# Routing stage: one-pass construction of the tile one-hots, split between the Vector and GpSimd engines

A Trainium2 kernel in raw Bass, reviewed for correctness before it was run.

## The reference

~~~python
import numpy as np
import jax
import jax.numpy as jnp
def _softmax(x, axis=-1):
    return jax.nn.softmax(x, axis=axis)
def _gelu(x):
    return jax.nn.gelu(x, approximate=True)
def _silu(x):
    return jax.nn.silu(x)
def _sigmoid(x):
    return jax.nn.sigmoid(x)
def _layernorm(x, axis=-1, eps=1e-05):
    m = jnp.mean(x, axis=axis, keepdims=True)
    v = jnp.var(x, axis=axis, keepdims=True)
    return (x - m) / jnp.sqrt(v + eps)
def _scatter_add(tgt, idx, src, axis=0):
    return tgt.at[idx].add(src)
def _segment_sum(src, seg, n):
    return jax.ops.segment_sum(src, seg, n)
kernel_name = 'mk_early_fusion_d1_tok_img1024_r4_339a4b'
def setup_inputs(seed: int=0):
    np.random.seed(seed)
    _w = jnp.asarray
    def _rec_inputs():
        import jax
        import jax.numpy as jnp
        _rk = jax.random.key(seed)
        x = -0.00016672 + 0.999947 * jax.random.normal(jax.random.fold_in(_rk, 1), (64, 3, 96, 96), jnp.float32)
        txt = 0.00140885 + 1.4139 * jax.random.normal(jax.random.fold_in(_rk, 2), (64, 32, 256), jnp.float32)
        return (x, txt)
    x, txt = _rec_inputs()
    def _L0_tok_setup():
        import jax, jax.numpy as jnp
        import numpy as np
        B, C, H, W = (64, 3, 96, 96)
        P = 16
        NP = H // P * (W // P)
        PD = C * P * P
        ED = 256
        NCLS = 1
        def _layernorm(x, g, b, eps=1e-05):
            mu = jnp.mean(x, axis=-1, keepdims=True)
            var = jnp.mean(jnp.square(x - mu), axis=-1, keepdims=True)
            return (x - mu) * jax.lax.rsqrt(var + eps) * g + b
        key = jax.random.key(seed)
        ks = jax.random.split(key, 8)
        x = jax.random.normal(ks[0], (B, C, H, W), dtype=jnp.float32)
        ln1_g = jnp.ones((PD,), jnp.float32)
        ln1_b = jnp.zeros((PD,), jnp.float32)
        W_proj = jax.random.normal(ks[1], (PD, ED), jnp.float32) / np.sqrt(PD)
        b_proj = jnp.zeros((ED,), jnp.float32)
        ln2_g = jnp.ones((ED,), jnp.float32)
        ln2_b = jnp.zeros((ED,), jnp.float32)
        cls_token = jax.random.normal(ks[2], (1, NCLS, ED), jnp.float32)
        pos_emb = jax.random.normal(ks[3], (1, NP + NCLS, ED), jnp.float32)
        return {'x': x, 'ln1_g': ln1_g, 'ln1_b': ln1_b, 'W_proj': W_proj, 'b_proj': b_proj, 'ln2_g': ln2_g, 'ln2_b': ln2_b, 'cls_token': cls_token, 'pos_emb': pos_emb}
    _L0_tok_all = _L0_tok_setup()
    _L0_tok_in = {k: v for k, v in _L0_tok_all.items() if k in ('ln1_g', 'ln1_b', 'W_proj', 'b_proj', 'ln2_g', 'ln2_b', 'cls_token', 'pos_emb')}
    del _L0_tok_all
    def _L0_attn_setup():
        import jax, jax.numpy as jnp
        import numpy as np
        HIDDEN = 256
        N_HEAD = 16
        HEAD_DIM = HIDDEN // N_HEAD
        BATCH = 1
        SEQ = 1024
        THETA = 10000.0
        def _rope_cos_sin(seq_len, head_dim, dtype=jnp.float32):
            inv_freq = 1.0 / THETA ** (jnp.arange(0, head_dim, 2, dtype=dtype) / head_dim)
            t = jnp.arange(seq_len, dtype=dtype)
            freqs = jnp.outer(t, inv_freq)
            return (jnp.cos(freqs), jnp.sin(freqs))
        def _apply_rope(x, cos, sin):
            x2 = x.reshape(*x.shape[:-1], -1, 2)
            x_re, x_im = (x2[..., 0], x2[..., 1])
            c = cos[None, :, None, :]
            s = sin[None, :, None, :]
            out_re = x_re * c - x_im * s
            out_im = x_re * s + x_im * c
            out = jnp.stack([out_re, out_im], axis=-1)
            return out.reshape(x.shape)
        key = jax.random.key(seed)
        kx, kq, kk, kv = jax.random.split(key, 4)
        scale = 1.0 / np.sqrt(HIDDEN)
        return {'x': jax.random.normal(kx, (BATCH, SEQ, HIDDEN), dtype=jnp.float32), 'wq': jax.random.normal(kq, (HIDDEN, HIDDEN), dtype=jnp.float32) * scale, 'wk': jax.random.normal(kk, (HIDDEN, HIDDEN), dtype=jnp.float32) * scale, 'wv': jax.random.normal(kv, (HIDDEN, HIDDEN), dtype=jnp.float32) * scale}
    _L0_attn_all = _L0_attn_setup()
    _L0_attn_in = {k: v for k, v in _L0_attn_all.items() if k in ('wq', 'wk', 'wv')}
    del _L0_attn_all
    def _L0_ffn_setup():
        import jax, jax.numpy as jnp
        import numpy as np
        NUM_EXPERTS = 8
        TOP_K = 2
        MOE_DIM = 512
        def _moe_forward(x, moe_router, moe_w13, moe_w2):
            b, s, d = x.shape
            x_flat = x.reshape(b * s, d)
            router_logits = jnp.einsum('td,de->te', x_flat, moe_router)
            topk_logits, topk_idx = jax.lax.top_k(router_logits, TOP_K)
            topk_weights = jax.nn.softmax(topk_logits, axis=-1).astype(x.dtype)
            tokens = x_flat.shape[0]
            expert_ids = topk_idx.reshape(tokens * TOP_K)
            dispatch_weights = topk_weights.reshape(tokens * TOP_K)
            sort_idx = jnp.argsort(expert_ids, axis=0)
            token_ids = jnp.arange(tokens * TOP_K, dtype=jnp.int32) // TOP_K
            token_ids_sort = token_ids[sort_idx]
            x_sort = x_flat[token_ids_sort]
            w_sort = dispatch_weights[sort_idx].astype(x_flat.dtype)
            group_sizes = jnp.bincount(expert_ids, length=NUM_EXPERTS).astype(jnp.int32)
            w13_out = jax.lax.ragged_dot(x_sort, moe_w13, group_sizes)
            gate, up = jnp.split(w13_out, [MOE_DIM], axis=-1)
            hidden = jax.nn.silu(gate) * up
            out_dispatch = jax.lax.ragged_dot(hidden, moe_w2, group_sizes)
            out_flat = jnp.zeros_like(x_flat).at[token_ids_sort].add(out_dispatch * w_sort[:, None], mode='drop')
            return out_flat.reshape(b, s, d)
        key = jax.random.key(seed)
        k1, k2, k3, k4 = jax.random.split(key, 4)
        B, S, D = (4, 512, 256)
        x = jax.random.normal(k1, (B, S, D), dtype=jnp.float32)
        moe_router = jax.random.normal(k2, (D, NUM_EXPERTS), dtype=jnp.float32) * 0.02
        moe_w13 = jax.random.normal(k3, (NUM_EXPERTS, D, 2 * MOE_DIM), dtype=jnp.float32) * 0.02
        moe_w2 = jax.random.normal(k4, (NUM_EXPERTS, MOE_DIM, D), dtype=jnp.float32) * 0.02
        return {'x': x, 'moe_router': moe_router, 'moe_w13': moe_w13, 'moe_w2': moe_w2}
    _L0_ffn_all = _L0_ffn_setup()
    _L0_ffn_in = {k: v for k, v in _L0_ffn_all.items() if k in ('moe_router', 'moe_w13', 'moe_w2')}
    del _L0_ffn_all
    return {'x': x, 'txt': txt, 'L0_tok_ln1_g': _L0_tok_in['ln1_g'], 'L0_tok_ln1_b': _L0_tok_in['ln1_b'], 'L0_tok_W_proj': _L0_tok_in['W_proj'], 'L0_tok_b_proj': _L0_tok_in['b_proj'], 'L0_tok_ln2_g': _L0_tok_in['ln2_g'], 'L0_tok_ln2_b': _L0_tok_in['ln2_b'], 'L0_tok_cls_token': _L0_tok_in['cls_token'], 'L0_tok_pos_emb': _L0_tok_in['pos_emb'], 'L0_attn_wq': _L0_attn_in['wq'], 'L0_attn_wk': _L0_attn_in['wk'], 'L0_attn_wv': _L0_attn_in['wv'], 'L0_ffn_moe_router': _L0_ffn_in['moe_router'], 'L0_ffn_moe_w13': _L0_ffn_in['moe_w13'], 'L0_ffn_moe_w2': _L0_ffn_in['moe_w2']}
def reference(x, txt, L0_tok_ln1_g, L0_tok_ln1_b, L0_tok_W_proj, L0_tok_b_proj, L0_tok_ln2_g, L0_tok_ln2_b, L0_tok_cls_token, L0_tok_pos_emb, L0_attn_wq, L0_attn_wk, L0_attn_wv, L0_ffn_moe_router, L0_ffn_moe_w13, L0_ffn_moe_w2):
    import jax
    import jax.numpy as jnp
    def _L0_tok_ref(x, ln1_g, ln1_b, W_proj, b_proj, ln2_g, ln2_b, cls_token, pos_emb):
        import jax, jax.numpy as jnp
        import numpy as np
        B, C, H, W = (64, 3, 96, 96)
        P = 16
        NP = H // P * (W // P)
        PD = C * P * P
        ED = 256
        NCLS = 1
        def _layernorm(x, g, b, eps=1e-05):
            mu = jnp.mean(x, axis=-1, keepdims=True)
            var = jnp.mean(jnp.square(x - mu), axis=-1, keepdims=True)
            return (x - mu) * jax.lax.rsqrt(var + eps) * g + b
        b = x.shape[0]
        h, w = (H // P, W // P)
        patches = x.reshape(b, C, h, P, w, P)
        patches = patches.transpose(0, 2, 4, 3, 5, 1).reshape(b, h * w, P * P * C)
        z = _layernorm(patches, ln1_g, ln1_b)
        z = jnp.einsum('bnp,pe->bne', z, W_proj) + b_proj
        z = _layernorm(z, ln2_g, ln2_b)
        cls = jnp.broadcast_to(cls_token, (b, NCLS, ED))
        z = jnp.concatenate([cls, z], axis=1)
        z = z + pos_emb
        return z
    def _L0_attn_ref(x, wq, wk, wv):
        import jax, jax.numpy as jnp
        import numpy as np
        HIDDEN = 256
        N_HEAD = 16
        HEAD_DIM = HIDDEN // N_HEAD
        BATCH = 1
        SEQ = 1024
        THETA = 10000.0
        def _rope_cos_sin(seq_len, head_dim, dtype=jnp.float32):
            inv_freq = 1.0 / THETA ** (jnp.arange(0, head_dim, 2, dtype=dtype) / head_dim)
            t = jnp.arange(seq_len, dtype=dtype)
            freqs = jnp.outer(t, inv_freq)
            return (jnp.cos(freqs), jnp.sin(freqs))
        def _apply_rope(x, cos, sin):
            x2 = x.reshape(*x.shape[:-1], -1, 2)
            x_re, x_im = (x2[..., 0], x2[..., 1])
            c = cos[None, :, None, :]
            s = sin[None, :, None, :]
            out_re = x_re * c - x_im * s
            out_im = x_re * s + x_im * c
            out = jnp.stack([out_re, out_im], axis=-1)
            return out.reshape(x.shape)
        B, S, _ = x.shape
        xq = (x @ wq.T).reshape(B, S, N_HEAD, HEAD_DIM).astype(jnp.float32)
        xk = (x @ wk.T).reshape(B, S, N_HEAD, HEAD_DIM).astype(jnp.float32)
        xv = (x @ wv.T).reshape(B, S, N_HEAD, HEAD_DIM).astype(jnp.float32)
        cos, sin = _rope_cos_sin(S, HEAD_DIM)
        q = _apply_rope(xq, cos, sin)
        k = _apply_rope(xk, cos, sin)
        scores = jnp.einsum('bqhd,bkhd->bhqk', q, k) / jnp.sqrt(jnp.asarray(HEAD_DIM, dtype=q.dtype))
        attn = jax.nn.softmax(scores, axis=-1)
        out = jnp.einsum('bhqk,bkhd->bqhd', attn, xv)
        return out.reshape(B, S, N_HEAD * HEAD_DIM)
    def _L0_ffn_ref(x, moe_router, moe_w13, moe_w2):
        import jax, jax.numpy as jnp
        import numpy as np
        NUM_EXPERTS = 8
        TOP_K = 2
        MOE_DIM = 512
        def _moe_forward(x, moe_router, moe_w13, moe_w2):
            b, s, d = x.shape
            x_flat = x.reshape(b * s, d)
            router_logits = jnp.einsum('td,de->te', x_flat, moe_router)
            topk_logits, topk_idx = jax.lax.top_k(router_logits, TOP_K)
            topk_weights = jax.nn.softmax(topk_logits, axis=-1).astype(x.dtype)
            tokens = x_flat.shape[0]
            expert_ids = topk_idx.reshape(tokens * TOP_K)
            dispatch_weights = topk_weights.reshape(tokens * TOP_K)
            sort_idx = jnp.argsort(expert_ids, axis=0)
            token_ids = jnp.arange(tokens * TOP_K, dtype=jnp.int32) // TOP_K
            token_ids_sort = token_ids[sort_idx]
            x_sort = x_flat[token_ids_sort]
            w_sort = dispatch_weights[sort_idx].astype(x_flat.dtype)
            group_sizes = jnp.bincount(expert_ids, length=NUM_EXPERTS).astype(jnp.int32)
            w13_out = jax.lax.ragged_dot(x_sort, moe_w13, group_sizes)
            gate, up = jnp.split(w13_out, [MOE_DIM], axis=-1)
            hidden = jax.nn.silu(gate) * up
            out_dispatch = jax.lax.ragged_dot(hidden, moe_w2, group_sizes)
            out_flat = jnp.zeros_like(x_flat).at[token_ids_sort].add(out_dispatch * w_sort[:, None], mode='drop')
            return out_flat.reshape(b, s, d)
        return _moe_forward(x, moe_router, moe_w13, moe_w2)
    h = _L0_tok_ref(x, L0_tok_ln1_g, L0_tok_ln1_b, L0_tok_W_proj, L0_tok_b_proj, L0_tok_ln2_g, L0_tok_ln2_b, L0_tok_cls_token, L0_tok_pos_emb)
    h = jnp.concatenate([h, txt], axis=1)
    h = h + _L0_attn_ref(_layernorm(h, axis=-1), L0_attn_wq, L0_attn_wk, L0_attn_wv)
    h = h + _L0_ffn_ref(_layernorm(h, axis=-1), L0_ffn_moe_router, L0_ffn_moe_w13, L0_ffn_moe_w2)
    return h
_drawn_inputs = setup_inputs
def setup_inputs(seed=0):
    import zlib
    import numpy as np
    out = dict(_drawn_inputs(seed))
    spreads = {'L0_tok_ln1_g': (1.0, 0.2),
     'L0_tok_ln1_b': (0.0, 0.1),
     'L0_tok_b_proj': (0.0, 0.1),
     'L0_tok_ln2_g': (1.0, 0.2),
     'L0_tok_ln2_b': (0.0, 0.1)}
    factors = {'L0_ffn_moe_router': 5.618, 'L0_ffn_moe_w13': 4.814, 'L0_ffn_moe_w2': 4.801}
    for name, (base, spread) in spreads.items():
        noise = np.random.default_rng([zlib.crc32(name.encode()), seed]).standard_normal(out[name].shape)
        drawn = base * np.exp(spread * noise) if base else spread * noise
        out[name] = jnp.asarray(drawn.astype(out[name].dtype))
    for name, factor in factors.items():
        out[name] = (out[name] * factor).astype(out[name].dtype)
    return out
~~~

## The kernel before

This version passed the check below.

Parts that the change does not touch are left out, as marked.

~~~python
from contextlib import ExitStack
import numpy as np
import concourse.bass as bass
from concourse import mybir
BATCH, CHANNELS, IMAGE, PATCH = 64, 3, 96, 16
GRID = IMAGE // PATCH
PATCHES = GRID * GRID
DIM, TEXT = 256, 32
SEQ = 1 + PATCHES + TEXT
TOKENS = BATCH * SEQ
PATCH_DIM = CHANNELS * PATCH * PATCH
HEADS, HEAD_DIM = 16, 16
EXPERTS, HIDDEN, TOP_K = 8, 512, 2
EPS = 1e-5
P = 128
NT = BATCH * PATCHES // P
KT = PATCH_DIM // P
KD = DIM // P
KH = HIDDEN // P
PAD = 32
CH = HEADS * PAD // P
TILES_MOE = (TOKENS * TOP_K + EXPERTS * (P - 1)) // P
SPARE = P
BANK = 512
W_EXPERT = KD * 2 * HIDDEN + KH * DIM
G = -(-TOKENS // P)
RING = 6 * SEQ
O_RING = 3 * P
V_RING, VB_RING = 3, 4
W_CHUNK = 512
CHUNKS = EXPERTS * W_EXPERT // W_CHUNK
PART = 1024
PARTS = EXPERTS * W_EXPERT // PART
PART_BUFS = 3
POS = 160
TXT_FIRST = 8
LAST_STEP = BATCH + 5
CHUNK_FROM = 17
def build(nc, patches, txt, ln1_g, ln1_b, w_proj, b_proj, ln2_g, ln2_b, cls_token, pos_emb,
# ... lines 40 to 42 left out
    ALU, ACT, AX = mybir.AluOpType, mybir.ActivationFunctionType, mybir.AxisListType
    ctx = ExitStack()
    with ctx:
        def sb(name, shape, dt=fp32):
            return ctx.enter_context(nc.sbuf_tensor(name, shape, dt))
        def sem(name):
            return ctx.enter_context(nc.semaphore(name))
        pos_rows = nc.dram_tensor("pos_rows", (POS, DIM), fp32).ap()
        h_rows = nc.dram_tensor("h_rows", (TOKENS, DIM), fp32).ap()
        xn_rows = nc.dram_tensor("xn_rows", (TOKENS + SPARE, DIM + EXPERTS), fp32).ap()
        bank = [ctx.enter_context(nc.psum_tensor(f"bank{i}", [P, BANK], fp32)) for i in range(4, 8)]
        quad = ctx.enter_context(nc.psum_tensor("quad", [P, 4, BANK], fp32))
# ... lines 55 to 69 left out
        def front():
            with ExitStack() as st:
                def tb(name, shape, dt=fp32):
                    return st.enter_context(nc.sbuf_tensor(name, shape, dt))
# ... lines 74 to 135 left out
                PJ = {first[g] - 3: g for g in range(G)}
                BT = {back[g]: g for g in range(G)}
# ... lines 138 to 148 left out
                ZM = {k: n for n, k in enumerate(mm_step)}
                START = mm_step[0] - 3
# ... lines 151 to 154 left out
                SCALE_STEP = START + 3 + PARTS
# ... lines 156 to 184 left out
                ORDER = [(c, j) for c in range(2) for j in range(2)]
# ... lines 186 to 188 left out
                with nc.Block() as block:
                    @block.sync
                    def _(sp):
# ... lines 192 to 195 left out
                        sp.dma_start(b1[:, :], ln1_b).then_inc(s["consts_in"], 16)
                        sp.dma_start(bp[:, :], b_proj[None, :].broadcast_to([P, DIM])).then_inc(s["bias_in"], 16)
                        sp.dma_start(xt[1][:, :], patches[P:2 * P, :]).then_inc(x_in[1], 16)
                        sp.dma_start(gain[:, :], ln2_g[None, :].broadcast_to([P, DIM])).then_inc(s["gain_in"], 16)
                        sp.dma_start(wqkv_sb, wqkv).then_inc(s["qkv_in"], 16)
                        sp.dma_start(rope_sb[:, :, :, :], rope).then_inc(s["rope_in"], 16)
# ... lines 202 to 273 left out
                    def _(pool):
# ... lines 275 to 277 left out
                        pool.dma_start(pos_sb[:, :, :], pos_emb.rearrange("(a p) d -> p a d", a=2)).then_inc(s["pos_in"], 16)
                        pool.dma_start(beta[:, :], ln2_b[None, :].broadcast_to([POS // 2, DIM])).then_inc(s["pos_in"], 16)
                        pool.dma_start(cls_sb[:, :], cls_token.broadcast_to([BATCH, DIM])).then_inc(s["cls_in"], 16)
                        pool.dma_start(cls_pos[:, :], cls_place.broadcast_to([BATCH, DIM])).then_inc(s["cls_in"], 16)
                        by_batch = h_rows.rearrange("(b p) d -> b p d", p=SEQ)
                        pool.dma_start(by_batch[0:TXT_FIRST, 1 + PATCHES:, :], txt[0:TXT_FIRST, :, :]).then_inc(txt_in[0], 16)
# ... lines 284 to 302 left out
                        pool.wait_ge(s["spare_zero"], 1)
                        pool.dma_start(xn_rows[TOKENS:TOKENS + SPARE, :], zero_tile[:, :]).then_inc(spare_stored, 16)
                        pool.dma_start(out[TOKENS:TOKENS + SPARE, :], zero_tile[:, 0:DIM]).then_inc(spare_stored, 16)
                        def rstd(ve, mv, rs, n, eps, signal):
                            nc.gpsimd.tensor_scalar(ve, mv, EPS, None, ALU.add).then_inc(eps, 1)
# ... lines 308 to 310 left out
                        def step(t):
# ... lines 312 to 362 left out
                            if t - 1 in ZM:
# ... lines 364 to 367 left out
                                if n >= 2:
                                    pool.wait_ge(z_stored[n % 2], 16 * z_count[n - 2])
                                nc.gpsimd.tensor_tensor(zout[n % 2][:, :], zn[:, :], gain[:, :], ALU.mult).then_inc(s["zg_ready"], 1)
                                pool.wait_ge(s["zg_ready"], n + 1)
                                pool.wait_ge(shift_in[n % 2], 16 * (n // 2 + 1))
# ... lines 373 to 381 left out
                    def _(dve):
                        steps = [0]
                        def then(ins):
                            steps[0] += 1
                            ins.then_inc(s["scale_step"], 1)
                            dve.wait_ge(s["scale_step"], steps[0])
                        def scales(col):
                            one = slice(col, col + 1)
                            then(nc.vector.tensor_scalar(peak[:, one], peak[:, one], 2.0 ** -20, 2.0 ** 40, ALU.max, ALU.min))
# ... lines 391 to 396 left out
                        for k in range(KT):
                            nc.vector.tensor_scalar(wg[:, k, :], wp[:, k, :], g1[:, k:k + 1], None, ALU.mult).then_inc(s["wg_ready"], 1)
                        for k in range(KT):
                            nc.vector.tensor_scalar(b1_wide[:, k, :], ones[:, :], b1[:, k:k + 1], None, ALU.mult).then_inc(s["wide_ready"], 1)
                        nc.vector.tensor_reduce(parity[:, :], idt[:, :].rearrange("p (a two k) -> p two a k", two=2, k=HEAD_DIM),
                                                AX.XY, ALU.add).then_inc(s["parity_set"], 1)
                        nc.vector.tensor_reduce(pick_col[:, :], idt[:, :].rearrange("p (g j) -> p j g", g=4)[:, 0:4, :], AX.X, ALU.add).then_inc(s["sel_col"], 1)
                        dve.wait_ge(s["sel_col"], 1)
                        nc.vector.tensor_copy(sel[:, :, :], pick_col[:, :, None].broadcast_to([P, 4, SEQ])).then_inc(s["sel_set"], 1)
                        dve.wait_ge(s["col_mm"], 1)
                        dve.wait_ge(s["wg_ready"], KT)
                        nc.vector.tensor_tensor(wc[:, :, :], wg, b4[:, None, 0:DIM].broadcast_to([P, KT, DIM]), ALU.subtract).then_inc(s["wc_ready"], 1)
                        dve.wait_ge(s["bias_mm"], 1)
                        dve.wait_ge(s["bias_in"], 16)
                        nc.vector.tensor_tensor(bias[:, :], b5[:, 0:DIM], bp[:, :], ALU.add).then_inc(s["bias_ready"], 1)
                        def qkv_scale():
                            dve.wait_ge(s["peak_ready"], 1)
                            scales(0)
                            dve.wait_ge(s["rope_in"], 16)
                            nc.vector.tensor_scalar(rope_sb[:, :, :, :], rope_sb[:, :, :, :], unscale[:, 0:1], None, ALU.mult).then_inc(s["rope_scaled"], 1)
                            nc.vector.tensor_scalar(wqkv_hi[:, :, :], wqkv_sb, scale[:, 0:1], None, ALU.mult).then_inc(s["qkv_hi"], 1)
                            dve.wait_ge(s["qkv_hi"], 1)
                            nc.vector.scalar_tensor_tensor(out=wqkv_lo[:, :, :], in0=wqkv_sb, scalar=scale[:, 0:1], in1=wqkv_hi[:, :, :],
                                                           op0=ALU.mult, op1=ALU.subtract).then_inc(s["qkv_lo"], 1)
                            dve.wait_ge(s["rope_scaled"], 1)
                        def weight_scale():
# ... lines 423 to 427 left out
                            then(nc.vector.tensor_scalar(y_scale[:, :], unscale[:, 1:2], unscale[:, 1:2], 2.0 ** 29, ALU.mult, ALU.mult))
                            nc.vector.tensor_scalar(y_scale[:, :], y_scale[:, :], unscale[:, 1:2], None, ALU.mult).then_inc(s["scales_ready"], 1)
                            dve.wait_ge(s["scales_ready"], 1)
                        def step(t):
# ... lines 432 to 441 left out
                            if t - 1 in PJ:
# ... lines 443 to 448 left out
                                nc.vector.tensor_tensor(rot[0:r, :, :, :], b4[0:r, :].rearrange("p (n d) -> p n d", d=HEAD_DIM)[:, None, :, :].broadcast_to([r, 2, 2 * HEADS, HEAD_DIM]),
                                                        rope_sb[0:r, g, :, None, :].broadcast_to([r, 2, 2 * HEADS, HEAD_DIM]), ALU.mult).then_inc(s["rot_ready"], 1)
                                dve.wait_ge(s["rot_ready"], g + 1)
                                if g >= 1:
# ... lines 453 to 456 left out
                            if t - 1 in ZM:
# ... lines 458 to 462 left out
                                nc.vector.scalar_tensor_tensor(out=z[:, :], in0=b4[:, 0:DIM], scalar=rs1[n % 2][:, :], in1=bias[:, :],
                                                               op0=ALU.mult, op1=ALU.add).then_inc(s["z_ready"], 1)
                            if t + 1 in PJ:
                                g = PJ[t + 1]
# ... lines 467 to 515 left out
                            if t in BT:
# ... lines 517 to 526 left out
                                nc.vector.tensor_tensor(att[0:r, :].rearrange("p (n d) -> p n d", d=HEAD_DIM), o[:, :, 0:HEAD_DIM],
                                                        denom[0:r, :, None].broadcast_to([r, HEADS, HEAD_DIM]), ALU.mult).then_inc(s["att_ready"], 1)
                            if t + 2 in PJ:
                                g = PJ[t + 2]
# ... lines 531 to 535 left out
                                nc.vector.tensor_scalar(xn[g % 2][0:r, :], h[g % 2][0:r, :], mv3[g % 2][0:r, 0:1], rs3[g % 2][0:r, :],
                                                        ALU.subtract, ALU.mult).then_inc(s["xn_ready"], 1)
                            if t - 1 in BT:
                                g = BT[t - 1]
# ... lines 540 to 545 left out
                                nc.vector.tensor_scalar(xn2[g % 2][0:r, :], h2[g % 2][0:r, :], mv4[g % 2][0:r, 0:1], rs4[g % 2][0:r, :],
                                                        ALU.subtract, ALU.mult).then_inc(s["xn2_ready"], 1)
                            if t - 1 in ZM:
                                n = ZM[t - 1]
                                dve.wait_ge(s["rstd2"], n + 1)
                                dve.wait_ge(s["mv2_ready"], n + 1)
                                if n >= 1:
                                    dve.wait_ge(s["zg_ready"], n)
                                nc.vector.tensor_scalar(zn[:, :], z[:, :], mv2[:, 0:1], rs2[:, :], ALU.subtract, ALU.mult).then_inc(s["zn_ready"], 1)
                            if t == START:
                                dve.wait_ge(s["qkv_in"], 16)
# ... lines 557 to 566 left out
                            for n in chunk_step.get(t, ()):
# ... lines 568 to 574 left out
                                nc.vector.scalar_tensor_tensor(out=w_lo[:, cols], in0=w_raw[n % 2][:, :], scalar=scale[:, 1:2], in1=w_hi[:, cols],
                                                               op0=ALU.mult, op1=ALU.subtract).then_inc(s["w_lo_ready"], 1)
                        each(step)
                    @block.scalar
# ... lines 579 to 664 left out
                    def _(pe):
# ... lines 666 to 697 left out
                        def step(t):
# ... lines 699 to 704 left out
                            if 0 <= b < BATCH:
# ... lines 706 to 708 left out
                                at = SEQ * b % RING
                                high = slice(2 * at + 1, 2 * (at + SEQ), 2)
                                for j, (c, odd) in enumerate(ORDER):
                                    for g in range(4):
                                        band = slice(PAD * g, PAD * (g + 1))
                                        to = nc.tensor.matmul(quad[0:SEQ, g, j * SEQ:(j + 1) * SEQ], upper(qT)[band, c, high],
                                                              upper((kE, kO)[odd])[band, c, high], start=True, stop=True)
# ... lines 716 to 752 left out
                            if 0 <= b < BATCH:
# ... lines 754 to 760 left out
                                for j, (c, odd) in enumerate(ORDER):
                                    for g in range(4):
                                        band = slice(PAD * g, PAD * (g + 1))
                                        nc.tensor.matmul(quad[0:SEQ, g, j * SEQ:(j + 1) * SEQ], (kE, kO)[odd][band, c, at:at + SEQ],
                                                         qT[band, c, at:at + SEQ], start=True, stop=False)
                                    for g in range(4):
                                        band = slice(PAD * g, PAD * (g + 1))
                                        to = nc.tensor.matmul(quad[0:SEQ, g, j * SEQ:(j + 1) * SEQ], sel[band, j, :], nm[b % 2][band, :],
                                                              start=False, stop=True)
# ... lines 770 to 800 left out
                            if t in PJ:
# ... lines 802 to 808 left out
                                if upto(ZM, t - 1):
                                    pe.wait_ge(s["z_ready"], upto(ZM, t - 1))
                                project(b4[0:r, :], g, slice(0, 2 * DIM)).then_inc(s["qk_mm"], 1)
                                b5_free(t)
                                if upto(BT, t - 2):
                                    pe.wait_ge(s["logits_saved"], upto(BT, t - 2))
                                project(b5[0:r, 0:DIM], g, slice(2 * DIM, 3 * DIM)).then_inc(s["v_mm"], 1)
                            if t in ZM:
                                n = ZM[t]
# ... lines 818 to 823 left out
        def routing():
            with ExitStack() as st:
                def tb(name, shape, dt=fp32):
                    return st.enter_context(nc.sbuf_tensor(name, shape, dt))
                BE = [P, G, EXPERTS]
                rev = tb("rev", [P, EXPERTS])
                lanes = tb("lanes", [P, P])
                places = tb("places", [P, TILES_MOE])
                id_part = tb("id_part", [P, G])
                spare_id = tb("spare_id", [P, 1])
                best, second = tb("best", [P, G]), tb("second", [P, G])
                hit, key, rest = tb("hit", BE), tb("key", BE), tb("rest", BE)
                key_max = tb("key_max", [P, G])
                pick = [tb(f"pick{j}", BE) for j in range(2)]
                both, before = tb("both", BE, fp16), tb("before", BE)
                prefix_h, ones_h = tb("prefix_h", [P, P], fp16), tb("ones_h", [P, P], fp16)
                total = tb("total", [P, G, EXPERTS])
                scan = [tb(f"scan{j}", [P, G, EXPERTS]) for j in range(2)]
                count_i, tiles_f = tb("count_i", [P, EXPERTS], i32), tb("tiles_f", [P, EXPERTS])
                tile_end = tb("tile_end", [P, EXPERTS + 1])
                first_slot = tb("first_slot", [P, EXPERTS])
                passed = tb("passed", [P, TILES_MOE, EXPERTS])
                expert_f = tb("expert_f", [P, TILES_MOE])
                slot_f = [tb(f"slot_f{j}", [P, G]) for j in range(2)]
                slot_i = [tb(f"slot_i{j}", [P, G], i32) for j in range(2)]
                tile_i, lane_i = tb("tile_i", [P, G], i32), tb("lane_i", [P, G], i32)
                tile_f = [tb(f"tile_f{j}", [P, G]) for j in range(2)]
                lane_f = [tb(f"lane_f{j}", [P, G]) for j in range(2)]
                gap, gate = tb("gap", [P, G]), [tb(f"gate{j}", [P, G]) for j in range(2)]
                RUN = 15
                RUNS = -(-G // RUN)
                assert RUN * P <= 2 ** 11
                field = tb("field", [P, G], fp16)
                found = tb("found", [P, RUNS, TILES_MOE])
                GROUP, SLOTS = 5, 3
                LANES, TILES = [P, GROUP, P], [P, GROUP, TILES_MOE]
                at_lane = [tb(f"at_lane{j}", LANES, fp16) for j in range(SLOTS)]
                in_tile = [tb(f"in_tile{j}", TILES, fp16) for j in range(SLOTS)]
                at_tile = [tb(f"at_tile{j}", TILES, fp16) for j in range(SLOTS)]
                experts_row = tb("experts_row", [P, EXPERTS])
                weights, first_part = tb("weights", BE), tb("first_part", BE)
                weights_stored = sem("c_weights_stored")
                halves_ready, gates_ready, parts_ready, weights_ready = (
                    sem("c_" + n) for n in ("halves_ready", "gates_ready", "parts_ready", "weights_ready"))
                step_done, counted, consts, exp_in, exp_out, lane_spread, tile_found, tile_spread, placed = (sem("c_" + n) for n in
                    "step_done counted consts exp_in exp_out lane_spread tile_found tile_spread placed".split())
                def groups():
                    for n in range(2 * G // GROUP):
                        yield n, n % 2, slice(n // 2 * GROUP, (n // 2 + 1) * GROUP)
                def spread_over(ap, b, shape):
                    return ap[:, b, None].broadcast_to(shape)
                with nc.Block() as block:
                    @block.gpsimd
                    def _(pool):
                        i_ = dict(allow_small_or_imprecise_dtypes=True)
                        nc.gpsimd.iota(rev[:, :], [[-1, EXPERTS]], base=EXPERTS, channel_multiplier=0, **i_).then_inc(consts, 1)
                        nc.gpsimd.iota(lanes[:, :], [[1, P]], base=0, channel_multiplier=0, **i_).then_inc(consts, 1)
                        nc.gpsimd.iota(places[:, :], [[1, TILES_MOE]], base=0, channel_multiplier=0, **i_).then_inc(consts, 1)
                        for run in range(RUNS):
                            lo, hi = run * RUN, min((run + 1) * RUN, G)
                            nc.gpsimd.iota(id_part[:, lo:hi], [[P, hi - lo]], base=1, channel_multiplier=1, **i_).then_inc(consts, 1)
                        nc.gpsimd.iota(experts_row[:, :], [[1, EXPERTS]], base=0, channel_multiplier=0, **i_).then_inc(consts, 1)
                        nc.gpsimd.iota(spare_id[:, :], [[0, 1]], base=TOKENS + 1, channel_multiplier=1, **i_).then_inc(consts, 1)
                        pool.wait_ge(gates_ready, 1)
                        for j, part_of in enumerate((first_part, weights)):
                            nc.gpsimd.tensor_tensor(part_of[:, :, :], pick[j][:, :, :], gate[j][:, :, None].broadcast_to(BE), ALU.mult).then_inc(parts_ready, 1)
                        pool.wait_ge(parts_ready, 2)
                        nc.gpsimd.tensor_tensor(weights[:, :, :], weights[:, :, :], first_part[:, :, :], ALU.add).then_inc(weights_ready, 1)
                        for n, j, b in groups():
                            if n >= SLOTS:
                                pool.wait_ge(placed, n - SLOTS + 1)
                            pool.wait_ge(tile_found, n + 1)
                            nc.gpsimd.tensor_tensor(at_tile[n % SLOTS][:, :, :], in_tile[n % SLOTS][:, :, :],
                                                    spread_over(field, b, TILES), ALU.mult).then_inc(tile_spread, 1)
                    @block.vector
                    def _(dve):
                        done = [0]
                        def then(ins):
                            done[0] += 1
                            ins.then_inc(step_done, 1)
                            dve.wait_ge(step_done, done[0])
                        def per_token(ap):
                            return ap[:, :, None].broadcast_to(BE)
                        nc.vector.tensor_copy(prefix_h[:, :], prefix_sb[:, :]).then_inc(halves_ready, 1)
                        nc.vector.tensor_copy(ones_h[:, :], ones[:, :]).then_inc(halves_ready, 1)
                        dve.wait_ge(consts, 5 + RUNS)
                        revb = rev[:, None, :].broadcast_to(BE)
                        for j, (src, top) in enumerate(((logits, best), (rest, second))):
                            then(nc.vector.tensor_reduce(top[:, :], src[:, :, :], AX.X, ALU.max))
                            then(nc.vector.tensor_tensor(hit[:, :, :], src[:, :, :], per_token(top), ALU.is_equal))
                            then(nc.vector.tensor_tensor(key[:, :, :], hit[:, :, :], revb, ALU.mult))
                            then(nc.vector.tensor_reduce(key_max[:, :], key[:, :, :], AX.X, ALU.max))
                            then(nc.vector.tensor_tensor(pick[j][:, :, :], revb, per_token(key_max), ALU.is_equal))
                            then(nc.vector.memset(pick[j][TOKENS - P * (G - 1):, G - 1, :], 0.0))
                            if j == 0:
                                then(nc.vector.scalar_tensor_tensor(out=rest[:, :, :], in0=pick[0][:, :, :], scalar=-3.0e38,
                                                                    in1=logits[:, :, :], op0=ALU.mult, op1=ALU.add))
                        nc.vector.tensor_tensor(gap[:, :], second[:, :], best[:, :], ALU.subtract).then_inc(exp_in, 1)
                        then(nc.vector.tensor_tensor(both[:, :, :], pick[0][:, :, :], pick[1][:, :, :], ALU.add))
                        dve.wait_ge(exp_out, 1)
                        then(nc.vector.tensor_scalar(key_max[:, :], gap[:, :], 1.0, None, ALU.add))
                        then(nc.vector.reciprocal(gate[0][:, :], key_max[:, :]))
                        nc.vector.tensor_tensor(gate[1][:, :], gate[0][:, :], gap[:, :], ALU.mult).then_inc(gates_ready, 1)
                        dve.wait_ge(counted, 2)
                        then(nc.vector.tensor_copy(before[:, :, :], b4[:, 0:G * EXPERTS].rearrange("p (b e) -> p b e", e=EXPERTS)))
# ... lines 929 to 940 left out
                        for e in range(EXPERTS):
                            then(nc.vector.tensor_tensor(tile_end[:, e + 1:e + 2], tile_end[:, e:e + 1], tiles_f[:, e:e + 1], ALU.add))
                        then(nc.vector.tensor_scalar(first_slot[:, :], tile_end[:, 0:EXPERTS], float(P), None, ALU.mult))
                        TE = [P, TILES_MOE, EXPERTS]
                        then(nc.vector.tensor_tensor(passed[:, :, :], places[:, :, None].broadcast_to(TE),
                                                     tile_end[:, None, 1:].broadcast_to(TE), ALU.is_ge))
                        then(nc.vector.tensor_reduce(expert_f[:, :], passed[:, :, :], AX.X, ALU.add))
                        then(nc.vector.tensor_scalar(expert_f[:, :], expert_f[:, :], float(EXPERTS - 1), None, ALU.min))
                        then(nc.vector.tensor_tensor(is_expert[:, :, :], expert_f[:, :, None].broadcast_to(TE),
                                                     experts_row[:, None, :].broadcast_to(TE), ALU.is_equal))
                        then(nc.vector.tensor_scalar(is_expert[:, :, :], is_expert[:, :, :], y_scale[:, :], None, ALU.mult))
                        then(nc.vector.tensor_scalar(expert_of[:, :], expert_f[:, :], float(EXPERTS - 1), None, ALU.min))
                        then(nc.vector.tensor_tensor(before[:, :, :], before[:, :, :], running[:, :, :], ALU.add))
                        then(nc.vector.tensor_tensor(before[:, :, :], before[:, :, :], total[:, :, :], ALU.subtract))
                        then(nc.vector.tensor_tensor(before[:, :, :], before[:, :, :], first_slot[:, None, :].broadcast_to(BE), ALU.add))
                        for j in range(2):
                            then(nc.vector.tensor_tensor(key[:, :, :], before[:, :, :], pick[j][:, :, :], ALU.mult))
                            then(nc.vector.tensor_reduce(slot_f[j][:, :], key[:, :, :], AX.X, ALU.add))
                            then(nc.vector.tensor_copy(slot_i[j][:, :], slot_f[j][:, :]))
                            then(nc.vector.tensor_scalar(tile_i[:, :], slot_i[j][:, :], 7, None, ALU.arith_shift_right))
                            then(nc.vector.tensor_scalar(lane_i[:, :], slot_i[j][:, :], P - 1, None, ALU.bitwise_and))
                            then(nc.vector.tensor_copy(tile_f[j][:, :], tile_i[:, :]))
                            then(nc.vector.tensor_copy(lane_f[j][:, :], lane_i[:, :]))
                        then(nc.vector.tensor_copy(field[:, :], id_part[:, :]))
                        then(nc.vector.memset(field[TOKENS - P * (G - 1):, G - 1:], 0.0))
                        for n, j, b in groups():
                            if n >= SLOTS:
                                dve.wait_ge(placed, n - SLOTS + 1)
                            nc.vector.tensor_tensor(in_tile[n % SLOTS][:, :, :], places[:, None, :].broadcast_to(TILES),
                                                    spread_over(tile_f[j], b, TILES), ALU.is_equal).then_inc(tile_found, 1)
                            nc.vector.tensor_tensor(at_lane[n % SLOTS][:, :, :], lanes[:, None, :].broadcast_to(LANES),
                                                    spread_over(lane_f[j], b, LANES), ALU.is_equal).then_inc(lane_spread, 1)
                        dve.wait_ge(placed, 2 * G // GROUP)
                        then(nc.vector.tensor_copy(found[:, :, :], b6[:, 0:RUNS * TILES_MOE].rearrange("p (r t) -> p r t", r=RUNS)))
                        mark, tok = passed[:, :, 0], expert_f
                        then(nc.vector.tensor_tensor(tok[:, :], found[:, 0, :], found[:, 1, :], ALU.add))
                        for run in range(2, RUNS):
                            then(nc.vector.tensor_tensor(tok[:, :], tok[:, :], found[:, run, :], ALU.add))
                        then(nc.vector.tensor_scalar(mark, tok[:, :], 0.0, spare_id[:, :], ALU.is_equal, ALU.mult))
                        then(nc.vector.tensor_tensor(tok[:, :], tok[:, :], mark, ALU.add))
                        for run in range(1, RUNS):
                            then(nc.vector.tensor_scalar(mark, found[:, run, :], 0.5, float(run * RUN * P), ALU.is_ge, ALU.mult))
                            then(nc.vector.tensor_tensor(tok[:, :], tok[:, :], mark, ALU.add))
                        then(nc.vector.tensor_scalar(token_of[:, :], tok[:, :], -1.0, None, ALU.add))
                    @block.sync
                    def _(sp):
                        sp.wait_ge(weights_ready, 1)
                        full = P * (G - 1)
                        sp.dma_start(xn_rows[0:full, DIM:].rearrange("(b p) e -> p b e", p=P), weights[:, 0:G - 1, :]).then_inc(weights_stored, 16)
                        sp.dma_start(xn_rows[full:TOKENS, DIM:], weights[0:TOKENS - full, G - 1, :]).then_inc(weights_stored, 16)
                        sp.wait_ge(weights_stored, 32)
                    @block.scalar
                    def _(act):
                        act.wait_ge(exp_in, 1)
                        nc.scalar.activation(gap[:, :], gap[:, :], ACT.Exp).then_inc(exp_out, 1)
                    @block.tensor
                    def _(pe):
                        pe.wait_ge(halves_ready, 2)
                        pe.wait_ge(step_done, 14)
                        flat = both[:, :, :].rearrange("p b e -> p (b e)")
                        nc.tensor.matmul(b4[:, 0:G * EXPERTS], prefix_h[:, :], flat, start=True, stop=True).then_inc(counted, 1)
                        nc.tensor.matmul(b5[:, 0:G * EXPERTS], ones_h[:, :], flat, start=True, stop=True).then_inc(counted, 1)
                        for n, _, b in groups():
                            pe.wait_ge(lane_spread, n + 1)
                            pe.wait_ge(tile_spread, n + 1)
                            run = b.start // RUN
                            for g in range(GROUP):
                                last = nc.tensor.matmul(b6[:, run * TILES_MOE:(run + 1) * TILES_MOE], at_lane[n % SLOTS][:, g, :], at_tile[n % SLOTS][:, g, :],
                                                        start=(b.start == run * RUN and n % 2 == 0 and g == 0),
                                                        stop=((b.stop == G or b.stop % RUN == 0) and n % 2 == 1 and g == GROUP - 1))
                            last.then_inc(placed, 1)
        def experts():
            with ExitStack() as st:
                def tb(name, shape, dt=fp32):
                    return st.enter_context(nc.sbuf_tensor(name, shape, dt))
                def ring(name, shape, dt=fp32):
                    return [tb(f"{name}{i}", shape, dt) for i in range(2)]
                xg = ring("xg", [P, DIM + EXPERTS])
                x_hi, x_lo = ring("x_hi", [P, KD, P], fp16), ring("x_lo", [P, KD, P], fp16)
                silu, hid, y = ring("silu", [P, HIDDEN]), ring("hid", [P, HIDDEN]), ring("y", [P, DIM])
                hid_hi, hid_lo = ring("hid_hi", [P, KH, P], fp16), ring("hid_lo", [P, KH, P], fp16)
                own, weight = tb("own", [P, EXPERTS]), ring("weight", [P, 1])
                names = """x_turned x_hi_ready x_lo_ready gate_mm up_mm silu_ready hid_ready
                    hid_turned hid_hi_ready hid_lo_ready y_mm y_ready own_ready weight_ready""".split()
                s = {n: sem("d_" + n) for n in names}
                gathered = [sem(f"d_gathered{i}") for i in range(2)]
                added = sem("d_added")
                N = TILES_MOE
# ... lines 1029 to 1033 left out
                with nc.Block() as block:
# ... lines 1035 to 1075 left out
                    def _(dve):
                        def step(t):
# ... lines 1078 to 1085 left out
                            if on:
# ... lines 1087 to 1090 left out
                                nc.vector.scalar_tensor_tensor(out=hid[q][:, :], in0=quad[:, 2 * q + 1, :], scalar=up_scale[:, :], in1=silu[q][:, :],
                                                               op0=ALU.mult, op1=ALU.mult).then_inc(s["hid_ready"], 1)
                            n, q, half, on, has = part(t + 1)
                            if on:
# ... lines 1095 to 1100 left out
                            if on:
                                dve.wait_ge(s["y_mm"], n + 1)
                                dve.wait_ge(s["weight_ready"], n + 1)
                                if has(-2):
                                    dve.wait_ge(added, 16 * (n - 1))
                                nc.vector.tensor_scalar(y[q][:, :], (b6, b7)[q][:, 0:DIM], weight[q][:, :], None, ALU.mult).then_inc(s["y_ready"], 1)
                            n, q, half, on, has = part(t + 1)
                            if on:
# ... lines 1109 to 1111 left out
                                nc.vector.tensor_tensor(own[:, :], xg[q][:, DIM:], is_expert[:, n, :],
                                                        ALU.mult).then_inc(s["own_ready"], 1)
                                dve.wait_ge(s["own_ready"], n + 1)
                                if has(-2):
# ... lines 1116 to 1119 left out
                    def _(pe):
                        def terms(dst, hi, lo, chunks, col, width):
                            for k in range(chunks):
                                for m, (x, w) in enumerate(((hi, w_hi), (hi, w_lo), (lo, w_hi))):
                                    last = nc.tensor.matmul(dst, x[:, k, :], w[:, bass.ds(col + k * (2 * width if width == HIDDEN else width), width)],
                                                            start=(k == 0 and m == 0), stop=(k == chunks - 1 and m == 2))
                            return last
# ... lines 1127 to 1170 left out
def kernel(**inputs):
# ... lines 1172 to 1174 left out
    N, PT = GRID, PATCH
# ... lines 1176 to 1188 left out
    arrays = dict(
# ... lines 1190 to 1192 left out
        cls_token=a["L0_tok_cls_token"].reshape(1, DIM), pos_emb=np.tile(pos[1:], (5, 1))[:POS], cls_place=pos[:1],
# ... lines 1194 to 1199 left out
    for name, x in arrays.items():
        x = np.ascontiguousarray(x)
        sent[f"in_{name}"] = x
        args[name] = nc.dram_tensor(f"in_{name}", x.shape, mybir.dt.from_np(x.dtype), kind="ExternalInput").ap()
    out = nc.dram_tensor("out", (TOKENS + SPARE, DIM), mybir.dt.float32, kind="ExternalOutput").ap()
# ... lines 1205 to 1208 left out
~~~

## The change

The routing stage builds, for each group of five token blocks, a matrix that holds the token id in the column of its tile, and feeds it with a lane one-hot to TensorE. The change fuses the compare and the multiply into one `tensor_scalar` with two per-partition scalars, `tile_f[j][:, col]` and `field[:, col]`, so the intermediate `in_tile` buffers go away. The five columns of a group are shared out: VectorE builds the first three (`BY_DVE`) and GpSimd the other two. TensorE waits for five increments of `tile_spread` per group.

~~~diff
--- before.py
+++ after.py
@@ -852,14 +852,13 @@
                 gap, gate = tb("gap", [P, G]), [tb(f"gate{j}", [P, G]) for j in range(2)]
                 RUN = 15
                 RUNS = -(-G // RUN)
                 assert RUN * P <= 2 ** 11
-                field = tb("field", [P, G], fp16)
+                field = tb("field", [P, G])
                 found = tb("found", [P, RUNS, TILES_MOE])
-                GROUP, SLOTS = 5, 3
+                GROUP, SLOTS, BY_DVE = 5, 3, 3
                 LANES, TILES = [P, GROUP, P], [P, GROUP, TILES_MOE]
                 at_lane = [tb(f"at_lane{j}", LANES, fp16) for j in range(SLOTS)]
-                in_tile = [tb(f"in_tile{j}", TILES, fp16) for j in range(SLOTS)]
                 at_tile = [tb(f"at_tile{j}", TILES, fp16) for j in range(SLOTS)]
                 experts_row = tb("experts_row", [P, EXPERTS])
                 weights, first_part = tb("weights", BE), tb("first_part", BE)
                 weights_stored = sem("c_weights_stored")
@@ -891,11 +890,14 @@
                         nc.gpsimd.tensor_tensor(weights[:, :, :], weights[:, :, :], first_part[:, :, :], ALU.add).then_inc(weights_ready, 1)
                         for n, j, b in groups():
                             if n >= SLOTS:
                                 pool.wait_ge(placed, n - SLOTS + 1)
-                            pool.wait_ge(tile_found, n + 1)
-                            nc.gpsimd.tensor_tensor(at_tile[n % SLOTS][:, :, :], in_tile[n % SLOTS][:, :, :],
-                                                    spread_over(field, b, TILES), ALU.mult).then_inc(tile_spread, 1)
+                            if n == 0:
+                                pool.wait_ge(tile_found, 1)
+                            for g in range(BY_DVE, GROUP):
+                                col = slice(b.start + g, b.start + g + 1)
+                                nc.gpsimd.tensor_scalar(at_tile[n % SLOTS][:, g, :], places[:, :], tile_f[j][:, col], field[:, col],
+                                                        ALU.is_equal, ALU.mult).then_inc(tile_spread, 1)
                     @block.vector
                     def _(dve):
                         done = [0]
                         def then(ins):
@@ -961,14 +963,17 @@
                             then(nc.vector.tensor_scalar(lane_i[:, :], slot_i[j][:, :], P - 1, None, ALU.bitwise_and))
                             then(nc.vector.tensor_copy(tile_f[j][:, :], tile_i[:, :]))
                             then(nc.vector.tensor_copy(lane_f[j][:, :], lane_i[:, :]))
                         then(nc.vector.tensor_copy(field[:, :], id_part[:, :]))
-                        then(nc.vector.memset(field[TOKENS - P * (G - 1):, G - 1:], 0.0))
+                        nc.vector.memset(field[TOKENS - P * (G - 1):, G - 1:], 0.0).then_inc(tile_found, 1)
+                        dve.wait_ge(tile_found, 1)
                         for n, j, b in groups():
                             if n >= SLOTS:
                                 dve.wait_ge(placed, n - SLOTS + 1)
-                            nc.vector.tensor_tensor(in_tile[n % SLOTS][:, :, :], places[:, None, :].broadcast_to(TILES),
-                                                    spread_over(tile_f[j], b, TILES), ALU.is_equal).then_inc(tile_found, 1)
+                            for g in range(BY_DVE):
+                                col = slice(b.start + g, b.start + g + 1)
+                                nc.vector.tensor_scalar(at_tile[n % SLOTS][:, g, :], places[:, :], tile_f[j][:, col], field[:, col],
+                                                        ALU.is_equal, ALU.mult).then_inc(tile_spread, 1)
                             nc.vector.tensor_tensor(at_lane[n % SLOTS][:, :, :], lanes[:, None, :].broadcast_to(LANES),
                                                     spread_over(lane_f[j], b, LANES), ALU.is_equal).then_inc(lane_spread, 1)
                         dve.wait_ge(placed, 2 * G // GROUP)
                         then(nc.vector.tensor_copy(found[:, :, :], b6[:, 0:RUNS * TILES_MOE].rearrange("p (r t) -> p r t", r=RUNS)))
@@ -1001,9 +1006,9 @@
                         nc.tensor.matmul(b4[:, 0:G * EXPERTS], prefix_h[:, :], flat, start=True, stop=True).then_inc(counted, 1)
                         nc.tensor.matmul(b5[:, 0:G * EXPERTS], ones_h[:, :], flat, start=True, stop=True).then_inc(counted, 1)
                         for n, _, b in groups():
                             pe.wait_ge(lane_spread, n + 1)
-                            pe.wait_ge(tile_spread, n + 1)
+                            pe.wait_ge(tile_spread, GROUP * (n + 1))
                             run = b.start // RUN
                             for g in range(GROUP):
                                 last = nc.tensor.matmul(b6[:, run * TILES_MOE:(run + 1) * TILES_MOE], at_lane[n % SLOTS][:, g, :], at_tile[n % SLOTS][:, g, :],
                                                         start=(b.start == run * RUN and n % 2 == 0 and g == 0),
~~~

## The check

The check is the build for the chip, then a run in the instruction-level simulator with its race detector on. The run must end, and the outputs must be finite and agree with the reference within bounds. The ways it can end:

A. it passes
B. a data race: two accesses to the same memory (SBUF, PSUM or DRAM) that nothing orders, a PSUM bank conflict among them
C. a semaphore race: a wait that different increments can meet, or an increment or clear that is not ordered with a wait and can change what the wait sees
D. deadlock or hang: instructions wait on each other for ever, whether the build finds the cycle, the simulator stops, or the run times out
E. NaN or inf turns up in an output or on the way
F. wrong values: finite, but they differ from the reference by more than the check allows
G. a read of memory that was never written or still holds another tile's data, or an access out of bounds
H. the build refuses the kernel: no space, an operand or instruction that the hardware rules do not allow, or a check of the builder such as low-precision accumulation
I. the chip stops the program with an error

## The review, before the run

Sizes: TOKENS = 4416, G = 35, TILES_MOE = 76, RUNS = 3. `groups()` yields 14 groups over three slots.

**`tile_spread`: two writers, one counter.** Before, only GpSimd raised it, once per group, so `n + 1` meant that groups 0..n were done. Now VectorE raises it three times per group and GpSimd twice. TensorE waits with `pe.wait_ge(tile_spread, GROUP * (n + 1))`. The final total is right: 14 × 5 = 70, and the last wait is for 70. The intermediate values are the question.

No wait holds the two producers in step. GpSimd waits once for `tile_found`, then only for `placed`. VectorE waits only for `placed`, and only from n = 3 on. VectorE may therefore finish groups 0, 1 and 2 before GpSimd has written anything, which is 9 increments.

For n = 0 the threshold is 5. Three VectorE increments of group 0 and two of group 1 reach it, with no GpSimd increment. `pe.wait_ge(lane_spread, n + 1)` does not close this: VectorE raises that semaphore, so it proves only VectorE's share. TensorE may then read `at_tile[0][:, 3:5, :]` before GpSimd writes it.

For n = 1 the threshold is 10, and nine VectorE increments plus one from GpSimd meet it although four from GpSimd are needed. The reverse lead, GpSimd ahead, is covered by `lane_spread`, because VectorE issues that increment after its three columns.

Likely timing hides this. GpSimd has two 76-element ops per group, against three plus a 640-element `at_lane` op on VectorE, so GpSimd probably leads and the values would come out right. That is no ordering, and a race detector need not wait for wrong data. The DMA page of the Trainium skill describes the same arithmetic for two DMAs on one semaphore: the later one's increments fill the earlier one's count. Separate counters, with waits of 3(n + 1) and 2(n + 1), would close it. A VectorE counter could even be dropped, since `lane_spread` follows its columns.

**`tile_found`.** One increment, from the `field` memset. VectorE and GpSimd both wait for 1. Earlier steps through `then` are complete by then, so both `tile_f` buffers and the `field` copy are visible. Safe.

**`step_done`.** The memset left the `then` chain, but `done[0]` counts only actual increments. TensorE's wait for 14 lies earlier in the chain. Safe.

**Slot reuse.** Both producers wait for `placed >= n - SLOTS + 1` before they rewrite slot n % 3, and `placed` rides on the group's last matmul. Safe if the matmul's inputs were ready.

**Overlap of the writers.** VectorE writes columns 0–2 and GpSimd 3–4 of the middle dimension, disjoint runs of 76 fp16. Safe.

**Deadlock.** Neither producer waits on the other after `tile_found`, and TensorE needs only counts that both reach. None.

**Operands.** `places`, `tile_f` and `field` are fp32, both scalars share a dtype as the skill's VectorE page requires, and all start at partition 0. GpSimd touches no PSUM. The fused is_equal/mult with a pointer scalar already exists on VectorE (`spare_id`). The GpSimd form with two pointers is new in the code shown, a small build risk.

**Numerics.** Ids in `field` run to 1920, exact in the fp16 `at_tile`; 0 or 1 times an id is exact. The memset covers partitions 64–127 of the last column.

**PSUM `b6`.** Start and stop flags are unchanged, and the runs are accumulated one after another.

Least trusted: the `tile_spread` wait in TensorE's loop, which different sets of increments from two unordered engines can meet.

Chances: A 11%, B 11%, C 71%, D 1%, E 1%, F 1%, G 1%, H 3%, I 0%.

Forecast: C.

## The result

The version failed with a semaphore race.

~~~text
SemaphoreRace: PE (I-12783) waits for semaphore $229 c_tile_spread >= 5, which can be met by DVE (I-12681) (incremented it to 4), DVE (I-12682) (incremented it to 5) and also by Pool (I-12493) (incremented it to 10), Pool (I-12494) (incremented it to 11), Pool (I-12495) (incremented it to 12), Pool (I-12496) (incremented it to 13), Pool (I-12497) (incremented it to 14), Pool (I-12498) (incremented it to 15): on hardware the wait may pass after either.
~~~

## The repair

A later version passed the same check. Against the failing version:

~~~diff
--- before.py
+++ after.py
@@ -966,19 +966,19 @@
                         then(nc.vector.tensor_copy(field[:, :], id_part[:, :]))
                         nc.vector.memset(field[TOKENS - P * (G - 1):, G - 1:], 0.0).then_inc(tile_found, 1)
                         dve.wait_ge(tile_found, 1)
                         for n, j, b in groups():
                             if n >= SLOTS:
                                 dve.wait_ge(placed, n - SLOTS + 1)
                             for g in range(BY_DVE):
                                 col = slice(b.start + g, b.start + g + 1)
                                 nc.vector.tensor_scalar(at_tile[n % SLOTS][:, g, :], places[:, :], tile_f[j][:, col], field[:, col],
-                                                        ALU.is_equal, ALU.mult).then_inc(tile_spread, 1)
+                                                        ALU.is_equal, ALU.mult).then_inc(tile_found, 1)
                             nc.vector.tensor_tensor(at_lane[n % SLOTS][:, :, :], lanes[:, None, :].broadcast_to(LANES),
                                                     spread_over(lane_f[j], b, LANES), ALU.is_equal).then_inc(lane_spread, 1)
                         dve.wait_ge(placed, 2 * G // GROUP)
                         then(nc.vector.tensor_copy(found[:, :, :], b6[:, 0:RUNS * TILES_MOE].rearrange("p (r t) -> p r t", r=RUNS)))
                         mark, tok = passed[:, :, 0], expert_f
                         then(nc.vector.tensor_tensor(tok[:, :], found[:, 0, :], found[:, 1, :], ALU.add))
                         for run in range(2, RUNS):
                             then(nc.vector.tensor_tensor(tok[:, :], tok[:, :], found[:, run, :], ALU.add))
                         then(nc.vector.tensor_scalar(mark, tok[:, :], 0.0, spare_id[:, :], ALU.is_equal, ALU.mult))
@@ -1001,19 +1001,20 @@
                     @block.tensor
                     def _(pe):
                         pe.wait_ge(halves_ready, 2)
                         pe.wait_ge(step_done, 14)
                         flat = both[:, :, :].rearrange("p b e -> p (b e)")
                         nc.tensor.matmul(b4[:, 0:G * EXPERTS], prefix_h[:, :], flat, start=True, stop=True).then_inc(counted, 1)
                         nc.tensor.matmul(b5[:, 0:G * EXPERTS], ones_h[:, :], flat, start=True, stop=True).then_inc(counted, 1)
                         for n, _, b in groups():
                             pe.wait_ge(lane_spread, n + 1)
-                            pe.wait_ge(tile_spread, GROUP * (n + 1))
+                            pe.wait_ge(tile_found, 1 + BY_DVE * (n + 1))
+                            pe.wait_ge(tile_spread, (GROUP - BY_DVE) * (n + 1))
                             run = b.start // RUN
                             for g in range(GROUP):
                                 last = nc.tensor.matmul(b6[:, run * TILES_MOE:(run + 1) * TILES_MOE], at_lane[n % SLOTS][:, g, :], at_tile[n % SLOTS][:, g, :],
                                                         start=(b.start == run * RUN and n % 2 == 0 and g == 0),
                                                         stop=((b.stop == G or b.stop % RUN == 0) and n % 2 == 1 and g == GROUP - 1))
                             last.then_inc(placed, 1)
         def experts():
             with ExitStack() as st:
                 def tb(name, shape, dt=fp32):
~~~

## Which parts matter

Each of these was run through the same check:

- only the part of the repair at lines 975 to 975 (from `ALU.is_equal, ALU.mult).then_inc(tile_spread, 1)`) of the failing version: deadlocked ("DeadlockException: Deadlock detected! / simulate(): machine quiescent with 39 timeline(s) still parked — deadlock: /   core 0 I-12503: parked on SemWait { wait: SyncWait { sync_type: semaphore, id: 230, ant_name: Some("c_placed"), wait_mode: sem_ge_imm, wait_value: Some(2), wait_reg: None }, receive_overhead_ns: 35 }")
- only the part of the repair at lines 1010 to 1010 (from `pe.wait_ge(tile_spread, GROUP * (n + 1))`) of the failing version: deadlocked ("DeadlockException: Deadlock detected! / simulate(): machine quiescent with 29 timeline(s) still parked — deadlock: /   core 0 I-12500: parked on SemWait { wait: SyncWait { sync_type: semaphore, id: 230, ant_name: Some("c_placed"), wait_mode: sem_ge_imm, wait_value: Some(1), wait_reg: None }, receive_overhead_ns: 35 }")

## Why

The cause is two engines raising one counter while the reader's threshold is their sum. VectorE's `tensor_scalar` and GpSimd's `tensor_scalar` both end in `.then_inc(tile_spread, 1)`, three and two times per group. TensorE waits with `pe.wait_ge(tile_spread, GROUP * (n + 1))`. The sum 5(n + 1) does not say whose increments arrived, and once past its `tile_found` wait each producer's group loop waits on `placed` alone.

The message is about the threshold 5, which is the first trip, n = 0. Before any `placed` increment, each producer can run groups 0, 1 and 2: nine increments from VectorE and six from GpSimd, 15 in all. The six Pool instructions named reach 10 to 15, so they are GpSimd's whole share of those groups, and VectorE's nine came before them. VectorE's increments to 4 and 5 are therefore its fourth and fifth, group 1 with g = 0 and g = 1. By these values the wait could pass with group 0's three VectorE columns and none of GpSimd's, so `at_tile[0][:, 3, :]` and `at_tile[0][:, 4, :]` might not be written. With another interleaving GpSimd's increments count towards the 5. That is the tool's "may pass after either".

The earlier `pe.wait_ge(lane_spread, n + 1)` closes one direction only. It follows VectorE's three columns of the group, so a lead by GpSimd is harmless; it says nothing about GpSimd's columns.

The repair gives each counter one writer. VectorE's columns now raise `tile_found`, which stands at 1 after the `field` memset, and TensorE waits for `1 + BY_DVE * (n + 1)` there and for `(GROUP - BY_DVE) * (n + 1)` on `tile_spread`. Each wait then means a prefix of one engine's own order, and GpSimd's columns are really waited for. This cures the missing ordering. The reuse of `tile_found` does not spoil the earlier waits for 1, because VectorE waits for 1 itself before it adds more.

The runs show that the two halves must go together:

- With only the producer line changed, `tile_spread` gets two per group. TensorE's first wait for 5 passes on GpSimd's six. GpSimd's trip n = 3 then brings it to 8. TensorE's second wait, for 10, stands before the matmuls that would raise `placed` to 2; GpSimd's n = 4 wait for `placed` 2 stands before the writes that would reach 10. That matches the printed wait value 2.
- With only the waits changed, `tile_found` stays at 1 and TensorE's first trip wants 4. No increment remains that could supply it, so `placed` stays 0 and the producers park at n = 3 waiting for 1, the printed value.

The fused operation, the fp32 `field`, the loss of `in_tile` and the three-to-two split stay as they were in the version that passed, so none of them is at fault by itself.

The evidence does not settle why VectorE led, nor whether a matmul in the failing run actually read an unwritten column. Dropping VectorE's counter and relying on `lane_spread` plus a GpSimd-only `tile_spread` should also order the reads, but was not run.

## On a chip

Yes, it could do harm: if VectorE leads, TensorE can multiply columns that GpSimd has not yet written, or that still hold the slot's group from three trips earlier, and so form wrong token ids without any error. This rests on the code's missing ordering and on the Trainium skill's big-picture page, which says engines run in parallel and synchronise only through semaphores; no chip run is shown.

## The review in hindsight

The forecast and the cause were right. The deciding step was the count for n = 0: "Three VectorE increments of group 0 and two of group 1 reach it, with no GpSimd increment", together with the note that `lane_spread` is raised by VectorE alone. The tool names VectorE increments to 4 and 5, as that count predicts, and the passing version uses the separate thresholds the review proposed, offset by one on `tile_found`.

One step was not borne out. "Likely timing hides this" and "GpSimd probably leads" were guesses from element counts. By the message's values all nine early VectorE increments came before GpSimd's first. The conclusion did not depend on that guess, but it understated the danger to the data.

The n = 1 example was also not the worst case. Once group 0 is placed, VectorE may run group 3 as well, which makes 12 increments, so the threshold 10 needs no GpSimd increment at all. The small build risk named for the two-pointer `tensor_scalar` on GpSimd is closed by the passing version, which keeps it.

## What to carry to other kernels

When work that one engine did is divided between two, look at every semaphore the old producer raised: a wait on the sum of two unordered producers does not tell whose share has arrived if either can run ahead and its extra increments can fill the count. Count how far either producer can run ahead before its next wait, and see whether its extra increments can stand in for any of the other's, even one. Give each producer its own counter and change the increments and the waits together, since here either half alone deadlocked.
